# Graph network layer: gathered edge network, maximum per destination node, residual

A Trainium2 kernel in raw Bass, and a series of changes to it. Each change is traced through the code, then its result is given.

The edges are cut into chunks of 1024, eight for each of 128 partitions, and the engines work on pairs of chunks in a software pipeline. For each chunk the pool gathers seven of the eight source rows per partition from `h_dram` into a ring of 16 slots in `feat`, and the tensor engine with the DVE selects the eighth through one-hot keys. The tensor engine transposes the features and runs two layers in PSUM, with bias and rectification on the scalar engine. The DVE then scans for running maxima, the tensor engine places the last value of each destination by a one-hot product, and the DVE merges a window of 64 columns into `best`. Every handover between engines, and the reuse of every ring slot, is ordered by explicit semaphore counts, and a flag selects a slower path when the destinations do not fit the windows.

## The inputs

The reference program's inputs, by name, type and shape:

~~~text
x: float32 [12500, 32]
src: int32 [412500]
dst: int32 [412500]
edge_attr_32: float32 [412500, 32]
L0_gnn_W1: float32 [96, 64]
L0_gnn_b1: float32 [64]
L0_gnn_W2: float32 [64, 32]
L0_gnn_b2: float32 [32]
~~~

## The kernel

This version passes the check below. Parts that the changes do not touch are left out, as marked.

~~~python
from contextlib import ExitStack
import concourse.bass as bass
from concourse import mybir
F32 = mybir.dt.float32
F32R = mybir.dt.float32r
BF16 = mybir.dt.bfloat16
I32 = mybir.dt.int32
U32 = mybir.dt.uint32
ALU = mybir.AluOpType
ACT = mybir.ActivationFunctionType
AX = mybir.AxisListType
P = 128
Q = 4
COLS = 8
CE = P * COLS
RING = 8
FOUR = RING // 2
UNROLL = 2 * RING
TWO = 2
UP = UNROLL // TWO
IDX = 4 * RING
PRE = 5
GK = COLS - 1
SA = 14
SG = 7
ROUND = 1.5 * 2 ** 23
WIN = 64
ANY = P * Q
OUT_PART = 28
EPS = 1e-5
def gnn_layer(nc, x, src, dst, edge_attr, W1, b1, W2, b2, src_cols, dst_first, attr_rows, sel_rows, sel_cols, out):
    N, D = x.shape
    E = src.shape[0]
    HID = W1.shape[1]
    C = -(-E // CE)
    LAST = E - CE
    T = -(-N // P)
    TAIL = N - (T - 1) * P
    TG = -(-T // Q)
    NB = -(-C // P)
    NP_ROWS = T * P + WIN
    assert D == 32 and HID == 64 and W2.shape[1] == D and C % TWO == 1
    FULLP = N // T
    REST = N - FULLP * T
    assert FULLP < P and T == SA * SG
    CPAD = sel_rows.shape[0]
    SN = SA * D
    h_dram = nc.dram_tensor("h_rows", (N, D), F32, kind="Internal").ap()
    term_dram = nc.dram_tensor("term_rows", (NP_ROWS + 1, 2 * HID), F32, kind="Internal").ap()
    term_blocks = bass.AP(term_dram.tensor, 0, [[HID, 2], [2 * HID, NP_ROWS], [1, 2 * HID]])
    loc_dram = nc.dram_tensor("loc_rows", (2, C, ANY), BF16, kind="Internal").ap()
    keep_dram = nc.dram_tensor("keep_rows", (Q, C, 2 * P), BF16, kind="Internal").ap()
    key_dram = nc.dram_tensor("key_rows", (CPAD, P), F32, kind="Internal").ap()
    def rows_of(b):
        return min(P, C - b * P)
    ctx = ExitStack()
    with ctx:
        def sb(name, shape, dt=F32):
            return ctx.enter_context(nc.sbuf_tensor(name, shape, dt))
        def pb(name, shape=(P, 4 * P)):
            return ctx.enter_context(nc.psum_tensor(name, list(shape), F32))
        def sem(name):
            return ctx.enter_context(nc.semaphore(name))
# ... lines 64 to 126 left out
        shared = dst_rows[:].rearrange("p b e -> p (b e)")
        LOCS, KEEPS = RING * ANY // 2, RING * P
        loc_ring = shared[:, 0:LOCS].bitcast(BF16).rearrange("p (r e) -> p r e", e=ANY)
        keep_ring = shared[:, LOCS:LOCS + KEEPS].bitcast(BF16).rearrange("p (r n) -> p r n", n=2 * P)
        key_ring = shared[:, LOCS + KEEPS:LOCS + 2 * KEEPS].bitcast(F32).rearrange("p (r e) -> p r e", e=P)
        any_dst = loc_ring[0:1, 0:2, :].rearrange("p r e -> p (r e)").bitcast(I32)
        ps_feat = pb("ps_feat")
        ps_hid = pb("ps_hid", (P, 2, 4 * P))
        ps_val = pb("ps_val")
        ps_turned = pb("ps_turned")
        ps_picked = pb("ps_picked")
        ps_iota = pb("ps_iota")
        ps_spare = pb("ps_spare")
        ps_flag = ps_turned[:, 2 * P:3 * P]
        ps_sel = ps_spare[:, 0:SN]
        ps_made = [ps_val, ps_spare]
        end_bank = [ps_feat[:], ps_hid[:, 0, :], ps_turned[:], ps_picked[:]]
        ps_place = ps_iota[:, 0:WIN]
        iota_view = ps_place.unsqueeze(1).broadcast_to([P, TWO * COLS, WIN])
        key_place = ps_iota[:, WIN:WIN + SG]
        fin_bank = [ps_feat[:], ps_hid[:, 0, :], ps_val[:], ps_spare[:]]
        PIECES = [(0, FULLP // 16 * 16), (FULLP // 16 * 16, FULLP)]
        s_names = """const_ready root_ready blocks_ready w_in row_pad pads dst_in firsts_in x_win_in
            cent_done sq_done var_ready std_ready norm_step h_even_done h_stored
            base_step fall_done keep_staged end_staged half_ready end_turned end_kept loc_staged stage_pad zeros_ready term_stored
            chunk_begun feat_turned feat_t_ready edge_hot_ready hid_sum hid_ready val_sum val_ready
            best_half run_ready ends_turned ends_ready ends_split pick_ready best_done best_zero
            check_step worst_ready flag_turned flag_ready
            fin_turned fin_max fin_step out_ready out_done
            key_pad key_in key_step key_made key_out off_step table_ready hots_made sel_sum sel_step sel_ready
            any_in any_gather_begun any_turned any_t_ready any_hid_sum any_hid_ready
            any_val_sum any_val_ready any_begun any_zero any_done any_all_done"""
        S = {n: sem(n) for n in s_names.split()}
        s_gather = [sem(f"gathered{r}") for r in range(UNROLL)]
        s_idx = [sem(f"idx_in{n}") for n in range(IDX // RING)]
        s_keep = [sem(f"keep_in{n}") for n in range(2)]
        s_key = [sem(f"key_in{n}") for n in range(2)]
        s_aux = [sem(f"aux_in{n}") for n in range(2)]
        s_x = [sem(f"x_in{n}") for n in range(2)]
        s_hwin = [sem(f"h_win_in{n}") for n in range(4)]
        s_any_gather = [sem(f"any_gathered{q}") for q in range(Q)]
        s_staged_out = [sem(f"stage_out{n}") for n in range(2)]
        s_ht_turned, s_ht_out, s_term_made, s_term_out = (
            [sem(f"{n}{par}") for par in range(2)]
            for n in ("ht_turned", "ht_out", "term_made", "term_out"))
        SPLIT = NP_ROWS - 3 * T * D // 2
        halves = [(0, T // 2), (T // 2, T)]
        NPART = FULLP + 1
        part = Q * -(-TG // 4)
        h_parts = [(a, min(a + part, T)) for a in range(0, T, part)]
        out_parts = [(a, min(a + OUT_PART, T)) for a in range(0, T, OUT_PART)]
        PER_HALF = [16 * (sum(z > a for a, z in PIECES) + (REST > t0)) for t0, _ in halves]
        EVEN = sum(PER_HALF)
        attr = edge_attr.rearrange("e f -> (e f)")
        AW = 4 * P
        NBD = 4 + 2 + 2 + 2 * Q
        AUX = 16 * (2 + FOUR)
        NP, NG = -(-C // TWO), -(-C // FOUR)
        LOOPS = (NP - PRE) // UP
        TURN = 16 * GK
        def known(s):
            return isinstance(s, int)
        def later(i, n):
            return not known(i) or n > 0
        def steps(eng, step, after={}):
            for v in range(PRE):
                step(0, v)
                if v in after:
                    after[v]()
            with eng.Fori(0, LOOPS) as i:
                for u in range(UP):
                    step(i, PRE + u)
            for v in range(PRE + UP * LOOPS, NP):
                step(0, v)
        def wide(i, v):
            return min(TWO, C - TWO * v) if known(i) else TWO
        def is_chunk(i, c):
            return not known(i) or c < C
        def load_rows(eng, s, half, count):
            lo = FOUR * half
            hi = lo + count
            eng.dma_start(loc_ring[:, lo:hi, :].rearrange("p c e -> p (c e)"),
                          loc_dram[:, bass.ds(s, count), :].rearrange("r c e -> r (c e)").unsqueeze(1)
                          .broadcast_to([2, WIN, count * ANY])).then_inc(s_aux[half], 16)
            eng.dma_start(feat_t[2 * D:P, lo:hi, :].rearrange("p c e -> p (c e)"),
                          attr_rows[:, s * AW:(s + count) * AW] if known(s)
                          else attr_rows[:, bass.ds(s * AW, count * AW)]).then_inc(s_aux[half], 16)
        def any_steps(eng, any_step):
            with eng.Fori(0, E // ANY) as c:
                any_step(c, c * ANY)
            any_step(E // ANY, E - ANY)
        def even_dmas(dma, dram, tile, to_dram, t0, t1, done):
            for a, z in PIECES:
                if z > a:
                    d = dram[a * T:z * T, :].rearrange("(p t) d -> p t d", t=T)[:, t0:t1, :]
                    s_ = tile[a:z, t0:t1, :]
                    (dma(d, s_) if to_dram else dma(s_, d)).then_inc(done, 16)
            t1 = min(t1, REST)
            if t1 > t0:
                d = dram[FULLP * T + t0:FULLP * T + t1, :].rearrange("(p t) d -> p t d", p=1)
                s_ = tile[FULLP:FULLP + 1, t0:t1, :]
                (dma(d, s_) if to_dram else dma(s_, d)).then_inc(done, 16)
        def win_dmas(dma, dram, tile, to_dram, t0, t1, done):
            full = min(t1, T - 1)
            d = dram[t0 * P:full * P, :].rearrange("(t p) d -> p t d", p=P)
            s_ = tile[:, t0:full, :]
            (dma(d, s_) if to_dram else dma(s_, d)).then_inc(done, 16)
            if t1 == T:
                d = dram[(T - 1) * P:N, :]
                s_ = tile[0:TAIL, T - 1, :]
                (dma(d, s_) if to_dram else dma(s_, d)).then_inc(done, 16)
        def node_terms(eng, copy, par):
            groups = list(range(par, TG, 2))
            def take_turned(n):
                eng.wait_ge(s_ht_turned[par], n + 1)
                if n >= 2:
                    eng.wait_ge(s_term_made[par], n - 1)
                copy(turned_h[par][:, n % 2, :], ps_made[par][:, 0:P]).then_inc(s_ht_out[par], 1)
# ... lines 245 to 255 left out
        def _(sp):
# ... lines 257 to 260 left out
            def load_terms(s, half, count):
                for slot in range(FOUR):
                    first = sp.value_load(firsts[0:1, bass.ds(s + min(slot, count - 1), 1)], min_val=0, max_val=N - 1)
                    sp.dma_start(term_ring[:, FOUR * half + slot, :], term_blocks[:, bass.ds(first, WIN), :]
                                 ).then_inc(s_aux[half], 16)
            def load_keep(s, half, count):
                lo = FOUR * half
                hi = lo + count
                sp.dma_start(keep_ring[:, lo:hi, :].rearrange("p c n -> p (c n)"),
                             keep_dram[:, bass.ds(s, count), :].rearrange("q c n -> q (c n)").unsqueeze(1)
                             .broadcast_to([Q, D, count * 2 * P])).then_inc(s_keep[half], 16)
            def load_idx(at, turn):
                sp.dma_start(idx[:, RING * turn:RING * turn + RING, :].rearrange("p c k -> p (c k)"),
                             src_cols[:, at:at + RING * COLS] if known(at) else src_cols[:, bass.ds(at, RING * COLS)]
                             ).then_inc(s_idx[turn], 16)
            def load_key(s, half):
                sp.dma_start(key_ring[:, FOUR * half:FOUR * half + FOUR, :].rearrange("p c e -> p (c e)"),
                             key_dram[bass.ds(s, FOUR), :].rearrange("c e -> (c e)").unsqueeze(0)
                             .broadcast_to([P, FOUR * P])).then_inc(s_key[half], 16)
# ... lines 280 to 344 left out
            def group(i, g):
                if is_chunk(i, FOUR * g + 3 * FOUR):
                    sp.wait_ge(S["hots_made"], i * UNROLL + 2 * g + 4)
                    load_key(i * (UNROLL * 2) + FOUR * g + 3 * FOUR, (g + 1) % 2)
                sp.wait_ge(S["hid_sum"], i * UNROLL + 2 * g + 2)
                if g % 2 == 0 and is_chunk(i, FOUR * g + 3 * RING):
                    load_idx(i * (UNROLL * 2 * COLS) + (FOUR * g + 3 * RING) * COLS, (g // 2 + 3) % 4)
                count = min(FOUR, C - FOUR * (g + 2)) if known(i) else FOUR
                load_terms(i * (UNROLL * 2) + FOUR * g + 2 * FOUR, g % 2, count)
                sp.wait_ge(S["run_ready"], i * UNROLL + 2 * g + 2)
                load_keep(i * (UNROLL * 2) + FOUR * g + 2 * FOUR, g % 2, count)
            with sp.Fori(0, (NG - 2) // 8) as i:
                for g in range(8):
                    group(i, g)
            for g in range((NG - 2) // 8 * 8, NG - 2):
                group(0, g)
            sp.wait_ge(S["best_done"], 1)
            sp.wait_ge(S["flag_ready"], 1)
            with sp.If(sp.value_load(flag[0:1, 0:1], min_val=0, max_val=1)):
                def any_step(c, at):
                    sp.wait_ge(S["any_done"], c + 1)
                    for r in range(2):
                        sp.dma_start(any_feat[:, r, 1, :, :],
                                     attr[bass.ds(at * D, ANY * D)].rearrange("(p r a k) -> p r a k", p=P, r=2, a=2)
                                     [:, r, :, :]).then_inc(S["any_in"], 16)
                    for n, vec in enumerate((src, dst)):
                        sp.dma_start(any_idx[:, n, :], vec[bass.ds(at, ANY)].rearrange("(p q) -> p q", q=Q)
                                     ).then_inc(S["any_in"], 16)
                    sp.dma_start(any_dst, dst[bass.ds(at, ANY)].rearrange("(a e) -> a e", a=1)
                                 ).then_inc(S["any_in"], 16)
# ... lines 375 to 380 left out
        def _(pool):
            nc.gpsimd.memset(ident[:], 0.0).then_inc(S["const_ready"], 1)
            pool.wait_ge(S["const_ready"], 1)
            nc.gpsimd.affine_select(out=ident[:], in_=ident[:], compare_op=ALU.not_equal, fill=1.0, base=0,
                                    pattern=[[-1, P]], channel_multiplier=1).then_inc(S["const_ready"], 1)
            nc.gpsimd.iota(iota_i[:], pattern=[[1, WIN]], base=1, channel_multiplier=0).then_inc(S["const_ready"], 1)
            nc.gpsimd.iota(place_i[:], pattern=[[0, 1]], base=0, channel_multiplier=1).then_inc(S["const_ready"], 1)
            nc.gpsimd.iota(key_i[:], pattern=[[1, SG]], base=0, channel_multiplier=SG).then_inc(S["const_ready"], 1)
            nc.gpsimd.iota(off_i[:], pattern=[[1, SA]], base=0, channel_multiplier=0).then_inc(S["const_ready"], 1)
            pool.wait_ge(S["blocks_ready"], 2)
            for a in range(2):
                for z, row in enumerate((0, 2 * D)):
                    k = 2 * D * z + D * a
                    pool.dma_start(w1_blk[k:k + D, HID * a:HID * a + HID], W1[row:row + D, :]).then_inc(S["w_in"], 16)
                pool.dma_start(w2_blk[HID * a:HID * a + HID, D * a:D * a + D], W2).then_inc(S["w_in"], 16)
                pool.dma_start(b1_col[HID * a:HID * a + HID, :], b1.rearrange("(p a) -> p a", a=1)).then_inc(S["w_in"], 16)
            pool.wait_ge(S["pads"], 1)
            for t in range(Q):
                pool.dma_start(w1_dst[D * t:D * t + D, t, :], W1[D:2 * D, :]).then_inc(S["w_in"], 16)
                pool.dma_start(b2_col[D * t:D * t + D, :], b2.rearrange("(p a) -> p a", a=1)).then_inc(S["w_in"], 16)
            pool.wait_ge(S["h_stored"], EVEN)
            def step(i, c):
                slot = c % UNROLL
                if c % RING == 0:
                    pool.wait_ge(s_idx[c // RING % 4], i * 16 + (c // IDX * 16 + 16))
                if c % TWO == 0 and (not known(i) or c >= UNROLL):
                    pool.wait_ge(S["feat_turned"], i * UNROLL + ((c - UNROLL) // TWO + 1))
                pool.sem_inc(S["chunk_begun"], 1)
                for k in range(GK):
                    nc.gpsimd.indirect_dma_start(
                        feat[:, slot, k, :], None, h_dram,
                        bass.IndirectOffsetOnAxis(ap=idx[:, c % IDX, k:k + 1].bitcast(U32), axis=0),
                    ).then_inc(s_gather[slot], 16)
            begin = UNROLL + (C - UNROLL) % IDX
            for c in range(begin):
                step(0, c)
            with pool.Fori(0, (C - begin) // IDX) as i:
                for u in range(IDX):
                    step(i, begin + u)
            pool.wait_ge(S["flag_ready"], 1)
            with pool.If(pool.value_load(flag[0:1, 0:1], min_val=0, max_val=1)):
                def any_step(c, at):
                    pool.wait_ge(S["any_in"], c * 80 + 80)
                    pool.sem_inc(S["any_gather_begun"], 1)
                    for q in range(Q):
                        for n, to in enumerate((any_feat[:, q // 2, 0, q % 2, :], any_dst_h[:, D * q:D * q + D])):
                            nc.gpsimd.indirect_dma_start(
                                to, None, h_dram,
                                bass.IndirectOffsetOnAxis(ap=any_idx[:, n, q:q + 1].bitcast(U32), axis=0),
                            ).then_inc(s_any_gather[q], 16)
                any_steps(pool, any_step)
            pool.wait_ge(S["x_win_in"], 32)
            for i, (a, z) in enumerate(out_parts):
                pool.wait_ge(S["fin_step"], i + 1)
                if z == T:
                    nc.gpsimd.tensor_add(result[0:TAIL, T - 1, :], result[0:TAIL, T - 1, :], x_even[0:TAIL, T - 1, :])
# ... lines 437 to 440 left out
        def _(pe):
            pe.wait_ge(S["const_ready"], 2)
            pe.wait_ge(S["w_in"], 16 * NBD)
            def turn_h(g):
                for n, (a, z) in enumerate(h_parts):
                    if a == Q * g:
                        pe.wait_ge(s_hwin[n], 32 if z == T else 16)
                if g >= 2:
                    pe.wait_ge(s_ht_out[g % 2], g // 2)
                pe.transpose(ps_made[g % 2][:, 0:P], h_win[:, Q * g:Q * g + Q, :].rearrange("p t d -> p (t d)"),
                             ident[:]).then_inc(s_ht_turned[g % 2], 1)
            def turn_features(i, v):
                n = wide(i, v)
                pe.wait_ge(S["sel_ready"], i * UNROLL + TWO * v + n)
                for c in range(TWO * v, TWO * v + n):
                    slot = c % UNROLL
                    pe.wait_ge(s_gather[slot], i * TURN + (c // UNROLL * TURN + TURN))
                    for b in range(2):
                        to = 2 * P * (c % TWO) + P * b
                        mm = pe.transpose(ps_feat[:, to:to + P],
                                          feat[:, slot, Q * b:Q * b + Q, :].rearrange("p q d -> p (q d)"), ident[:])
                mm.then_inc(S["feat_turned"], 1)
            for g in range(2):
                turn_h(g)
            pe.wait_ge(S["half_ready"], 1)
            for b in range(NB):
# ... lines 467 to 470 left out
                for k in range(COLS):
                    mm = pe.matmul(end_bank[b % 2 * 2 + k // Q][:, P * (k % Q):P * (k % Q) + r],
                                   end_stage[0:r, b % 2, :].rearrange("r (p k) -> r k p", k=COLS)[:, k, :],
                                   ident_half[0:r, 0:r], start=True, stop=True)
                mm.then_inc(S["end_turned"], 1)
            for g in range(TG):
                pe.wait_ge(s_ht_out[g % 2], g // 2 + 1)
                if g >= 2:
                    pe.wait_ge(s_term_out[g % 2], g // 2)
                pe.matmul(ps_made[g % 2][:, 2 * P:4 * P], turned_h[g % 2][:, g // 2 % 2, :],
                          w1_dst[:].rearrange("p t k -> p (t k)"), start=True, stop=True
                          ).then_inc(s_term_made[g % 2], 1)
                if g + 2 < TG:
                    turn_h(g + 2)
            def select(i, c):
                pe.wait_ge(S["hots_made"], i * UP + c // TWO + 1)
                if not known(i) or c > 0:
                    pe.wait_ge(S["sel_step"], i * UNROLL + c)
                for g in range(SG):
                    for half in range(2):
                        mm = pe.matmul(ps_sel, key_hot[:, c // TWO % 2, g, P * (c % TWO):P * (c % TWO) + P],
                                       table[half][:, g, :], start=(g == 0 and half == 0),
                                       stop=(g == SG - 1 and half == 1))
                mm.then_inc(S["sel_sum"], 1)
            def first_layer(i, v):
                pe.wait_ge(S["edge_hot_ready"], i * UP + v + 1)
                pe.wait_ge(S["feat_t_ready"], i * UP + v + 1)
                for c in range(wide(i, v)):
                    slot = (TWO * v + c) % RING
                    pe.matmul(ps_hid[:, c, :], w1_blk[:], feat_t[:, slot, :], start=True, stop=False,
                              skip_group_check=True)
                    mm = pe.matmul(ps_hid[:, c, :], term_ring[:, slot, :], edge_hot[:, c, :],
                                   start=False, stop=True, skip_group_check=True)
                mm.then_inc(S["hid_sum"], 1)
            def second_layer(i, v):
                n = wide(i, v)
                pe.wait_ge(S["hid_ready"], i * UP + v + 1)
                for r in range(2):
                    mm = pe.matmul(ps_val[HID * r:HID * r + HID, 0:n * 2 * P], w2_blk[:], hidden[:, 0:n, r, :],
                                   start=True, stop=True, skip_group_check=True)
                mm.then_inc(S["val_sum"], 1)
            def turn_ends(i, v):
                if not later(i, v):
                    pe.wait_ge(S["check_step"], 7)
                pe.wait_ge(S["run_ready"], i * UP + v + 1)
                for c in range(wide(i, v)):
                    for b in range(2):
                        to = 2 * P * c + P * b
                        mm = pe.transpose(ps_turned[:, to:to + P], running[:, c, b, :], ident[:])
                mm.then_inc(S["ends_turned"], 1)
            def pick_ends(i, v):
                pe.wait_ge(S["ends_split"], i * UP + v + 1)
                for c in range(wide(i, v)):
                    for b in range(2):
                        for half in range(2):
                            mm = pe.matmul(ps_picked[:, Q * WIN * c:Q * WIN * c + Q * WIN], ends[half][:, c, b, :],
                                           end_hot[:, c, Q * b:Q * b + Q, :].rearrange("p q n -> p (q n)"),
                                           start=(b == 0 and half == 0), stop=(b == 1 and half == 1))
                mm.then_inc(S["pick_ready"], 1)
            def step(i, v):
                if later(i, v):
                    first_layer(i, v - 1)
                if later(i, v - 1):
                    turn_ends(i, v - 2)
                turn_features(i, v)
                if is_chunk(i, TWO * v + 2):
                    select(i, TWO * v + 2)
                if later(i, v):
                    second_layer(i, v - 1)
                if later(i, v - 1):
                    pick_ends(i, v - 2)
                if is_chunk(i, TWO * v + 3):
                    select(i, TWO * v + 3)
            def turn_worst():
                pe.wait_ge(S["worst_ready"], 1)
                pe.transpose(ps_flag[0:1, :], worst[:], ident[:]).then_inc(S["flag_turned"], 1)
            for par in range(2):
                pe.wait_ge(s_term_out[par], (TG + 1 - par) // 2)
            pe.wait_ge(S["table_ready"], 2)
            for c in range(TWO):
                select(0, c)
            steps(pe, step, {1: turn_worst})
            first_layer(0, NP - 1)
            turn_ends(0, NP - 2)
            second_layer(0, NP - 1)
            pick_ends(0, NP - 2)
            turn_ends(0, NP - 1)
            pick_ends(0, NP - 1)
            pe.wait_ge(S["flag_ready"], 1)
            with pe.If(pe.value_load(flag[0:1, 0:1], min_val=0, max_val=1)):
                def any_step(c, at):
                    for q in range(Q):
                        pe.wait_ge(s_any_gather[q], c * 32 + 32)
                    for k in range(2):
                        pe.transpose(ps_feat[:, P * k:P * k + P],
                                     any_feat[:, k, :, :, :].rearrange("p z a d -> p (z a d)"), ident[:])
                    pe.transpose(ps_turned[:, 0:P], any_dst_h[:], ident[:]).then_inc(S["any_turned"], 1)
                    pe.wait_ge(S["any_t_ready"], c * 2 + 2)
                    for k in range(2):
                        pe.matmul(ps_hid[:, 0, P * k:P * k + P], w1_blk[:], feat_t[:, 0, P * k:P * k + P],
                                  start=True, stop=False, skip_group_check=True)
                        mm = pe.matmul(ps_hid[:, 0, P * k:P * k + P],
                                       w1_dst[:, 2 * k:2 * k + 2, :].rearrange("p t k -> p (t k)"), running[:, 0, 0, :],
                                       start=False, stop=True, skip_group_check=True)
                    mm.then_inc(S["any_hid_sum"], 1)
                    pe.wait_ge(S["any_hid_ready"], c + 1)
                    for k in range(2):
                        mm = pe.matmul(ps_val[HID * k:HID * k + HID, 0:P], w2_blk[:],
                                       hidden[:, 0, 0, P * k:P * k + P], start=True, stop=True, skip_group_check=True)
                    mm.then_inc(S["any_val_sum"], 1)
                any_steps(pe, any_step)
                pe.wait_ge(S["any_all_done"], 1)
            pe.wait_ge(S["best_done"], 1)
            for g in range(TG):
                if g >= len(fin_bank):
                    pe.wait_ge(S["fin_max"], g - len(fin_bank) + 1)
                bank = fin_bank[g % len(fin_bank)]
                for t in range(Q * g, min(Q * g + Q, T)):
                    mm = pe.transpose(bank[:, P * (t % Q):P * (t % Q) + P], best[:, P * t:P * t + P], ident[:])
                mm.then_inc(S["fin_turned"], 1)
        @block.scalar
        def _(act):
# ... lines 593 to 600 left out
            nc.scalar.copy(table[0][:].rearrange("p g (f a) -> p g a f", f=D),
                           h_even.rearrange("p (g a) f -> p g a f", a=SA)).then_inc(S["table_ready"], 1)
            act.wait_ge(S["base_step"], 3)
            for b in range(NB):
# ... lines 605 to 607 left out
                for half in range(2):
                    mm = nc.scalar.activation(
                        loc_stage[0:r, b % 2, :].rearrange("r (a c b p) -> r b p c a", a=2, b=2, c=2)[:, half, :, :, :],
                        dst_rows[0:r, b, ANY * half:ANY * half + ANY].rearrange("r (p c a) -> r p c a", c=2, a=2),
                        ACT.Identity, bias=base[0:r, 1, b:b + 1])
                mm.then_inc(S["loc_staged"], 1)
            for b in range(NB):
                r = rows_of(b)
# ... lines 616 to 622 left out
            def rectify(i, v):
                n = wide(i, v)
                act.wait_ge(S["hid_sum"], i * UP + v + 1)
                nc.scalar.activation(hidden[:, 0:n, :, :].rearrange("p c r n -> p c (r n)"), ps_hid[:, 0:n, :], ACT.Relu,
                                     bias=b1_col[:, 0:1]).then_inc(S["hid_ready"], 1)
                if v % 2:
                    s = FOUR * (v // 2 + 2)
                    if not known(i):
                        load_rows(act, i * UNROLL + s, v // 2 % 2, FOUR)
                    elif s < C:
                        load_rows(act, s, v // 2 % 2, min(FOUR, C - s))
            def take_ends(i, v):
                n = wide(i, v)
                act.wait_ge(S["ends_turned"], i * UP + v + 1)
                nc.scalar.copy(ends[0][:, 0:n, :, :].rearrange("p c b n -> p (c b n)"), ps_turned[:, 0:2 * P * n]
                               ).then_inc(S["ends_ready"], 1)
            def take_features(i, v):
                n, slot = wide(i, v), TWO * v % RING
                act.wait_ge(S["feat_turned"], i * UP + v + 1)
                for r in range(2):
                    mm = nc.scalar.copy(feat_t[0:2 * D, slot:slot + n, 2 * P * r:2 * P * r + 2 * P],
                                        ps_feat[2 * D * r:2 * D * r + 2 * D, 0:2 * P * n]
                                        .rearrange("p (c e) -> p c e", c=n))
                mm.then_inc(S["feat_t_ready"], 1)
            def add_bias(i, v):
                n = wide(i, v)
                act.wait_ge(S["val_sum"], i * UP + v + 1)
                nc.scalar.activation(ps_val[:, 0:2 * P * n], ps_val[:, 0:2 * P * n], ACT.Identity, bias=b2_col[:, 0:1]
                                     ).then_inc(S["val_ready"], 1)
            def step(i, v):
                if later(i, v):
                    rectify(i, v - 1)
                if later(i, v - 1):
                    take_ends(i, v - 2)
                take_features(i, v)
                if later(i, v):
                    add_bias(i, v - 1)
# ... lines 660 to 670 left out
                def any_step(c, at):
                    act.wait_ge(S["any_turned"], c + 1)
                    nc.scalar.copy(feat_t[:, 0, 0:2 * P], ps_feat[:, 0:2 * P]).then_inc(S["any_t_ready"], 1)
                    nc.scalar.copy(running[:, 0, 0, :], ps_turned[:, 0:P]).then_inc(S["any_t_ready"], 1)
                    act.wait_ge(S["any_hid_sum"], c + 1)
                    nc.scalar.activation(hidden[:, 0, 0, :], ps_hid[:, 0, 0:2 * P],
                                         ACT.Relu, bias=b1_col[:, 0:1]).then_inc(S["any_hid_ready"], 1)
                    act.wait_ge(S["any_val_sum"], c + 1)
                    nc.scalar.activation(running[:, 1, 0, :], ps_val[:, 0:P], ACT.Identity,
                                         bias=b2_col[:, 0:1]).then_inc(S["any_val_ready"], 1)
                any_steps(act, any_step)
        @block.vector
        def _(dve):
# ... lines 684 to 750 left out
            for b in range(NB):
# ... lines 752 to 779 left out
                for half in range(2):
                    lo = ANY * half
                    mm = nc.vector.scalar_tensor_tensor(
# ... lines 783 to 785 left out
                        op0=ALU.subtract, op1=ALU.mult)
                mm.then_inc(S["end_staged"], 1)
            nc.vector.tensor_reduce(places[:, 0, :], dst_rows[:, :, 0:Q], AX.X, ALU.min).then_inc(S["check_step"], 1)
            nc.vector.tensor_reduce(places[:, 1, :], dst_rows[:, :, CE - Q:CE], AX.X,
                                    ALU.max).then_inc(S["check_step"], 1)
            dve.wait_ge(S["check_step"], 2)
            nc.vector.tensor_tensor(places[:, 0, :], base[:, 0, :], places[:, 0, :],
                                    ALU.subtract).then_inc(S["check_step"], 1)
            nc.vector.tensor_tensor(places[:, 1, :], places[:, 1, :], base[:, 0, :],
                                    ALU.subtract).then_inc(S["check_step"], 1)
            dve.wait_ge(S["check_step"], 4)
            nc.vector.tensor_scalar(places[:, 1, :], places[:, 1, :], WIN - 1.0, None,
                                    ALU.subtract).then_inc(S["check_step"], 1)
            dve.wait_ge(S["check_step"], 5)
            nc.vector.tensor_reduce(wrong[:, NB:NB + 2], places[:], AX.X, ALU.max).then_inc(S["check_step"], 1)
            dve.wait_ge(S["check_step"], 6)
            nc.vector.tensor_reduce(worst[:], wrong[:], AX.X, ALU.max).then_inc(S["worst_ready"], 1)
            dve.wait_ge(S["const_ready"], 6)
# ... lines 804 to 810 left out
            def scan(i, v):
                n, slot = wide(i, v), TWO * v % RING
                if v % 2 == 0:
                    dve.wait_ge(s_keep[v // 2 % 2], i * 32 + (v // 4 * 16 + 16))
                dve.wait_ge(S["val_ready"], i * UP + v + 1)
                nc.vector.tensor_tensor_scan(running[:, 0:n, :, :].rearrange("p c b n -> p (c b n)"),
                                             keep_ring[:, slot:slot + n, :].rearrange("p c n -> p (c n)"),
                                             ps_val[:, 0:2 * P * n], 0.0, ALU.mult, ALU.max).then_inc(S["run_ready"], 1)
            def place_edges(i, v):
                n, slot = wide(i, v), TWO * v % RING
                if v % 2 == 0:
                    dve.wait_ge(s_aux[v // 2 % 2], i * (2 * AUX) + (v // 4 * AUX + AUX))
                if later(i, v):
                    dve.wait_ge(S["hid_sum"], i * UP + v)
                nc.vector.tensor_scalar(edge_hot[:, 0:n, :], loc_ring[:, slot:slot + n, :], place[:, 0:1], None,
                                        ALU.is_equal).then_inc(S["edge_hot_ready"], 1)
            def place_keys(i, v):
                slot = TWO * v % RING
                if v % 2 == 0:
                    dve.wait_ge(s_key[v // 2 % 2], i * 32 + (v // 4 * 16 + 16))
                nc.vector.tensor_tensor(
                    key_hot[:, v % 2, :, :],
                    key_ring[:, slot:slot + TWO, :].rearrange("p c e -> p (c e)").unsqueeze(1)
                    .broadcast_to([P, SG, TWO * P]),
                    key_place.unsqueeze(2).broadcast_to([P, SG, TWO * P]),
                    ALU.is_equal).then_inc(S["hots_made"], 1)
            def take_selected(i, c):
                if known(i) and c % TWO:
                    dve.wait_ge(S["sel_ready"], c)
                dve.wait_ge(S["sel_sum"], i * UNROLL + c + 1)
                nc.vector.scalar_tensor_tensor(
                    out=sel_tmp[:].rearrange("p (f a) -> p f a", a=SA),
                    in0=off_place[:].unsqueeze(1).broadcast_to([P, D, SA]),
                    scalar=offset[:, bass.ds(i * UNROLL + c, 1)],
                    in1=ps_sel.rearrange("p (f a) -> p f a", a=SA),
                    op0=ALU.is_equal, op1=ALU.mult).then_inc(S["sel_step"], 1)
                dve.wait_ge(S["sel_step"], i * UNROLL + c + 1)
                nc.vector.tensor_reduce(feat[:, c % UNROLL, GK, :], sel_tmp[:].rearrange("p (f a) -> p f a", a=SA),
                                        AX.X, ALU.add).then_inc(S["sel_ready"], 1)
            def place_ends(i, v):
                n, c = wide(i, v), TWO * v
                nc.vector.tensor_tensor(
                    end_hot[:, 0:n, :, :].rearrange("p c k n -> p (c k) n"), iota_view[:, 0:n * COLS, :],
                    (end_all[:, c:c + n, :] if known(i) else end_all[:, bass.ds(i * UNROLL + c, n), :])
                    .rearrange("p c k -> p (c k)").unsqueeze(2).broadcast_to([P, n * COLS, WIN]), ALU.is_equal)
            def split_ends(i, v):
                n = wide(i, v)
                dve.wait_ge(S["ends_ready"], i * UP + v + 1)
                flat = [ends[half][:, 0:n, :, :].rearrange("p c b n -> p (c b n)") for half in range(2)]
                nc.vector.tensor_tensor(flat[1], ps_turned[:, 0:2 * P * n], flat[0].bitcast(F32), ALU.subtract
                                        ).then_inc(S["ends_split"], 1)
            def keep_best(i, v):
                n = wide(i, v)
                dve.wait_ge(S["pick_ready"], i * UP + v + 1)
                if not later(i, v):
                    dve.wait_ge(S["best_zero"], 1)
                for c in range(n):
                    at = dve.value_load(firsts[0:1, bass.ds(i * UNROLL + TWO * v + c, 1)], min_val=0, max_val=N - 1)
                    if c > 0:
                        dve.wait_ge(S["best_half"], i * UP + v + 1)
                    for q in range(Q):
                        col = best[D * q:D * q + D, bass.ds(at, WIN)]
                        to = Q * WIN * c + WIN * q
                        mm = nc.vector.tensor_tensor(col, ps_picked[D * q:D * q + D, to:to + WIN], col, ALU.max)
                    if c == 0 and n > 1:
                        mm.then_inc(S["best_half"], 1)
                if known(i) and v == NP - 1:
                    mm.then_inc(S["best_done"], 1)
            def step(i, v):
                if later(i, v - 1):
                    scan(i, v - 2)
                    place_ends(i, v - 2)
                    split_ends(i, v - 2)
                place_edges(i, v)
                if is_chunk(i, TWO * v + 2):
                    take_selected(i, TWO * v + 2)
                if is_chunk(i, TWO * v + 4):
                    place_keys(i, v + 2)
                if later(i, v - 1):
                    keep_best(i, v - 2)
                if is_chunk(i, TWO * v + 3):
                    take_selected(i, TWO * v + 3)
                if known(i) and v == 1:
                    dve.wait_ge(S["term_stored"], 16 * (1 + len(h_parts)))
                    nc.vector.memset(term_stage, 0.0).then_inc(S["best_zero"], 1)
            def check():
                dve.wait_ge(S["flag_turned"], 1)
                nc.vector.tensor_reduce(flag_f[:], ps_flag[0:1, :], AX.X, ALU.max).then_inc(S["check_step"], 1)
                dve.wait_ge(S["check_step"], 7)
                nc.vector.tensor_scalar(flag[:], flag_f[:], 0.0, None, ALU.is_gt).then_inc(S["flag_ready"], 1)
            dve.wait_ge(S["const_ready"], 7)
            dve.wait_ge(S["off_step"], 5)
            dve.wait_ge(S["end_kept"], 2 * NB)
            dve.wait_ge(S["firsts_in"], 16)
            for v in range(2):
                place_keys(0, v)
            for c in range(TWO):
                take_selected(0, c)
            steps(dve, step, {1: check})
            scan(0, NP - 2)
            place_ends(0, NP - 2)
            split_ends(0, NP - 2)
            keep_best(0, NP - 2)
            scan(0, NP - 1)
            place_ends(0, NP - 1)
            split_ends(0, NP - 1)
            keep_best(0, NP - 1)
            dve.wait_ge(S["best_done"], 1)
            dve.wait_ge(S["flag_ready"], 1)
            with dve.If(dve.value_load(flag[0:1, 0:1], min_val=0, max_val=1)):
# ... lines 921 to 923 left out
                def any_step(c, at_):
                    dve.wait_ge(S["any_in"], c * 80 + 80)
                    dve.wait_ge(S["any_val_ready"], c + 1)
                    dve.sem_inc(S["any_begun"], 1)
                    with dve.Fori(0, P) as p:
                        for q in range(Q):
                            at = dve.value_load(any_dst[0:1, bass.ds(p * Q + q, 1)], min_val=0, max_val=N - 1)
                            col = best[D * q:D * q + D, bass.ds(at, 1)]
                            nc.vector.tensor_tensor(col, col, running[D * q:D * q + D, 1, 0, bass.ds(p, 1)], ALU.max)
                        dve.drain()
                    dve.sem_inc(S["any_done"], 1)
# ... lines 935 to 947 left out
_OUT = "out_dram"
def kernel(x, src, dst, edge_attr_32, L0_gnn_W1, L0_gnn_b1, L0_gnn_W2, L0_gnn_b2):
# ... lines 950 to 967 left out
    for name, a in given.items():
        a = np.ascontiguousarray(a)
        arrays[name + "_in"] = a
        aps[name] = nc.dram_tensor(name + "_in", a.shape, mybir.dt.from_np(a.dtype), kind="ExternalInput").ap()
    aps["out"] = nc.dram_tensor(_OUT, arrays["x_in"].shape, F32, kind="ExternalOutput").ap()
# ... lines 973 to 976 left out
~~~

## The check

Each version is built for the chip and then run in the instruction-level simulator with its race detector on. The run must end, and the outputs must be finite and agree with the reference within bounds. A version can fail by a data race (a PSUM bank conflict among them), a semaphore race, a deadlock, NaN or inf, wrong values, a read of memory that it has not written, or a refusal by the build. The simulator fills memory that was never written with NaN and refuses most reads of bytes that still belong to an earlier tile.

## Change 1, to the kernel above

This one passes the check and is taken as given; some later changes start from it.

~~~diff
--- before.py
+++ after.py
@@ -399,6 +399,20 @@
                 pool.dma_start(w1_dst[D * t:D * t + D, t, :], W1[D:2 * D, :]).then_inc(S["w_in"], 16)
                 pool.dma_start(b2_col[D * t:D * t + D, :], b2.rearrange("(p a) -> p a", a=1)).then_inc(S["w_in"], 16)
             pool.wait_ge(S["h_stored"], EVEN)
+            def follow(i, v, n):
+                if n == 0 and (not known(i) or v >= 2):
+                    pool.wait_ge(S["run_ready"], i * UNROLL + v - 1)
+                elif n == 3:
+                    pool.wait_ge(S["edge_hot_ready"], i * UNROLL + v + 1)
+                elif n == 6:
+                    pool.wait_ge(S["sel_ready"], i * IDX + TWO * v + 3)
+                elif n == 9:
+                    pool.wait_ge(S["hots_made"], i * UNROLL + v + 3)
+                elif n == 11:
+                    pool.wait_ge(S["sel_ready"], i * IDX + TWO * v + 4)
+                else:
+                    return
+                pool.sem_inc(S["followed"], 1)
             def step(i, c):
                 slot = c % UNROLL
                 if c % RING == 0:
~~~

## Change 2, to the kernel above

~~~diff
--- before.py
+++ after.py
@@ -150,7 +150,7 @@
             cent_done sq_done var_ready std_ready norm_step h_even_done h_stored
             base_step fall_done keep_staged end_staged half_ready end_turned end_kept loc_staged stage_pad zeros_ready term_stored
             chunk_begun feat_turned feat_t_ready edge_hot_ready hid_sum hid_ready val_sum val_ready
-            best_half run_ready ends_turned ends_ready ends_split pick_ready best_done best_zero
+            run_ready ends_turned ends_ready ends_split pick_ready best_done best_zero
             check_step worst_ready flag_turned flag_ready
             fin_turned fin_max fin_step out_ready out_done
             key_pad key_in key_step key_made key_out off_step table_ready hots_made sel_sum sel_step sel_ready
@@ -835,8 +835,6 @@
                     key_place.unsqueeze(2).broadcast_to([P, SG, TWO * P]),
                     ALU.is_equal).then_inc(S["hots_made"], 1)
             def take_selected(i, c):
-                if known(i) and c % TWO:
-                    dve.wait_ge(S["sel_ready"], c)
                 dve.wait_ge(S["sel_sum"], i * UNROLL + c + 1)
                 nc.vector.scalar_tensor_tensor(
                     out=sel_tmp[:].rearrange("p (f a) -> p f a", a=SA),
@@ -866,14 +864,10 @@
                     dve.wait_ge(S["best_zero"], 1)
                 for c in range(n):
                     at = dve.value_load(firsts[0:1, bass.ds(i * UNROLL + TWO * v + c, 1)], min_val=0, max_val=N - 1)
-                    if c > 0:
-                        dve.wait_ge(S["best_half"], i * UP + v + 1)
                     for q in range(Q):
                         col = best[D * q:D * q + D, bass.ds(at, WIN)]
                         to = Q * WIN * c + WIN * q
                         mm = nc.vector.tensor_tensor(col, ps_picked[D * q:D * q + D, to:to + WIN], col, ALU.max)
-                    if c == 0 and n > 1:
-                        mm.then_inc(S["best_half"], 1)
                 if known(i) and v == NP - 1:
                     mm.then_inc(S["best_done"], 1)
             def step(i, v):
~~~

The change removes the semaphore `best_half` with its wait and increment in `keep_best`, and the wait on `sel_ready` in `take_selected`. Two things are to be checked: whether the second chunk's updates of `best` are ordered after the first chunk's writes to overlapping columns, and whether `sel_tmp` is overwritten only after the previous `tensor_reduce` has read it.

In `keep_best` each chunk issues four `tensor_tensor` instructions, one per `q`, that read and write `best[D * q:D * q + D, bass.ds(at, WIN)]`. Two chunks share columns when their `firsts` lie fewer than 64 apart. Without `best_half`, only the DVE queue separates a write from the next read for the same `q`. Three instructions lie between them; the Trainium skill's page "VectorE: DVE Perf Modes" measures one as enough on a chip, but the race detector wants a semaphore. This fault starts at `v == 2`, so the next one is met first.

Before `steps`, `take_selected(0, 0)` writes `sel_tmp`, and its `tensor_reduce` then reads it and increments `sel_ready`. `take_selected(0, 1)` now waits only for `sel_sum` at 2 before it writes `sel_tmp`. That comes from `select(0, 1)`, which waited for `sel_step` at 1, an increment by the first `scalar_tensor_tensor`, one instruction ahead of the reduce.

No link of this chain includes the reduce. The second write to `sel_tmp` is unordered with that read, which is a data race.

Verdict: it fails with a data race.

Result: the version failed with a data race.

~~~text
RaceCondition: Single-core race (core 0)
WRITE(sel_tmp) without proper synchronization with prior op READ(sel_tmp) which is DVE instruction #106, but this WRITE is only synchronized with DVE instructions through #105.
Prior Instruction I-4686 : DVE TensorReduce wait:S[sel_step]>=1 out=[dt.float32@feat_set+224:[[4096, 128], [1, 32]]] in=[dt.float32@sel_tmp_set:[[448, 128], [14, 32], [1, 14]]] op=AluOpType.add axis=AxisListType.X  update:S[sel_ready]++1
[cut]
~~~

## Change 3, on top of change 1

This one passes the check and is taken as given; a later change starts from it.

~~~diff
--- before.py
+++ after.py
@@ -149,7 +149,7 @@
         s_names = """const_ready root_ready blocks_ready w_in row_pad pads dst_in firsts_in x_win_in
             cent_done sq_done var_ready std_ready norm_step h_even_done h_stored
             base_step fall_done keep_staged end_staged half_ready end_turned end_kept loc_staged stage_pad zeros_ready term_stored
-            chunk_begun feat_turned feat_t_ready edge_hot_ready hid_sum hid_ready val_sum val_ready
+            chunk_begun followed feat_turned feat_t_ready edge_hot_ready hid_sum hid_ready val_sum val_ready
             best_half run_ready ends_turned ends_ready ends_split pick_ready best_done best_zero
             check_step worst_ready flag_turned flag_ready
             fin_turned fin_max fin_step out_ready out_done
@@ -407,9 +407,9 @@
                 elif n == 6:
                     pool.wait_ge(S["sel_ready"], i * IDX + TWO * v + 3)
                 elif n == 9:
-                    pool.wait_ge(S["hots_made"], i * UNROLL + v + 3)
-                elif n == 11:
                     pool.wait_ge(S["sel_ready"], i * IDX + TWO * v + 4)
+                elif n == 11 and (not known(i) or v >= 2):
+                    pool.wait_ge(S["best_half"], i * UNROLL + v - 1)
                 else:
                     return
                 pool.sem_inc(S["followed"], 1)
~~~

## Change 4, to the kernel above

~~~diff
--- before.py
+++ after.py
@@ -21,6 +21,8 @@
 IDX = 4 * RING
 PRE = 5
 GK = COLS - 1
+LANES = 4
+NEAR = 2
 SA = 14
 SG = 7
 ROUND = 1.5 * 2 ** 23
@@ -149,7 +151,7 @@
         s_names = """const_ready root_ready blocks_ready w_in row_pad pads dst_in firsts_in x_win_in
             cent_done sq_done var_ready std_ready norm_step h_even_done h_stored
             base_step fall_done keep_staged end_staged half_ready end_turned end_kept loc_staged stage_pad zeros_ready term_stored
-            chunk_begun feat_turned feat_t_ready edge_hot_ready hid_sum hid_ready val_sum val_ready
+            chunk_begun paced feat_turned feat_t_ready edge_hot_ready hid_sum hid_ready val_sum val_ready
             best_half run_ready ends_turned ends_ready ends_split pick_ready best_done best_zero
             check_step worst_ready flag_turned flag_ready
             fin_turned fin_max fin_step out_ready out_done
@@ -183,7 +185,7 @@
         AUX = 16 * (2 + FOUR)
         NP, NG = -(-C // TWO), -(-C // FOUR)
         LOOPS = (NP - PRE) // UP
-        TURN = 16 * GK
+        TURN = 16 // LANES * GK
         def known(s):
             return isinstance(s, int)
         def later(i, n):
@@ -407,10 +409,15 @@
                     pool.wait_ge(S["feat_turned"], i * UNROLL + ((c - UNROLL) // TWO + 1))
                 pool.sem_inc(S["chunk_begun"], 1)
                 for k in range(GK):
+                    at = GK * c + k
+                    if at >= NEAR:
+                        pool.wait_ge(s_gather[(at - NEAR) % LANES],
+                                     i * (IDX * TURN) + 16 * ((at - NEAR) // LANES + 1))
+                        pool.sem_inc(S["paced"], 1)
                     nc.gpsimd.indirect_dma_start(
                         feat[:, slot, k, :], None, h_dram,
                         bass.IndirectOffsetOnAxis(ap=idx[:, c % IDX, k:k + 1].bitcast(U32), axis=0),
-                    ).then_inc(s_gather[slot], 16)
+                    ).then_inc(s_gather[at % LANES], 16)
             begin = UNROLL + (C - UNROLL) % IDX
             for c in range(begin):
                 step(0, c)
@@ -454,7 +461,8 @@
                 pe.wait_ge(S["sel_ready"], i * UNROLL + TWO * v + n)
                 for c in range(TWO * v, TWO * v + n):
                     slot = c % UNROLL
-                    pe.wait_ge(s_gather[slot], i * TURN + (c // UNROLL * TURN + TURN))
+                    for at in range(GK * c + GK - LANES, GK * c + GK):
+                        pe.wait_ge(s_gather[at % LANES], i * (UNROLL * TURN) + 16 * (at // LANES + 1))
                     for b in range(2):
                         to = 2 * P * (c % TWO) + P * b
                         mm = pe.transpose(ps_feat[:, to:to + P],
~~~

The change spreads the gathers' completions over `LANES` semaphores of `s_gather` and makes the pool await the gather `NEAR` places earlier before issuing each one from number `NEAR` on. Two things are to be checked: whether the pool's awaited count identifies that earlier gather, in the loop as before it, and whether the four waits in `turn_features` cover all `GK` gathers of the chunk.

Gather number `at = GK * c + k` adds 16 to lane `at % LANES`. Before issuing it when `at >= NEAR`, the pool awaits lane `(at - NEAR) % LANES` at `16 * ((at - NEAR) // LANES + 1)`, the lane's total after gather `at - 2`. Gathers up to `at - 1` have been issued by then, and the lane's next user is `at + 2`, so only gather `at - 2` can complete that count. Each lane thus carries one gather at a time. A pool turn covers 32 chunks, which are 224 gathers, 56 per lane, a rise of 896. `TURN` is 28 and `IDX * TURN` is 896, so the count names the same gather inside the loop.

`turn_features` awaits gathers 7c + 3 to 7c + 6, one on each lane. Gathers 7c, 7c + 1 and 7c + 2 were the previous users of the lanes of 7c + 4, 7c + 5 and 7c + 6, so those totals include them. A tensor engine turn covers 16 chunks, 28 gathers per lane, a rise of 448, which is `UNROLL * TURN`. All seven gathers have landed before the transposes read `feat`.

Verdict: it passes the check.

Result: the version passed the check.

## Change 5, on top of change 3

~~~diff
--- before.py
+++ after.py
@@ -21,6 +21,7 @@
 IDX = 4 * RING
 PRE = 5
 GK = COLS - 1
+LEAD = 2
 SA = 14
 SG = 7
 ROUND = 1.5 * 2 ** 23
@@ -133,18 +134,18 @@
         ps_feat = pb("ps_feat")
         ps_hid = pb("ps_hid", (P, 2, 4 * P))
         ps_val = pb("ps_val")
-        ps_turned = pb("ps_turned")
         ps_picked = pb("ps_picked")
         ps_iota = pb("ps_iota")
-        ps_spare = pb("ps_spare")
-        ps_flag = ps_turned[:, 2 * P:3 * P]
-        ps_sel = ps_spare[:, 0:SN]
-        ps_made = [ps_val, ps_spare]
-        end_bank = [ps_feat[:], ps_hid[:, 0, :], ps_turned[:], ps_picked[:]]
+        ps_spare = [pb(f"ps_spare{n}") for n in range(2)]
+        ps_turned = ps_val
+        ps_flag = ps_picked[:, 2 * P:3 * P]
+        ps_sel = [bank[:, 0:SN] for bank in ps_spare]
+        ps_made = [ps_val, ps_spare[0]]
+        end_bank = [ps_feat[:], ps_hid[:, 0, :], ps_hid[:, 1, :], ps_picked[:]]
         ps_place = ps_iota[:, 0:WIN]
         iota_view = ps_place.unsqueeze(1).broadcast_to([P, TWO * COLS, WIN])
         key_place = ps_iota[:, WIN:WIN + SG]
-        fin_bank = [ps_feat[:], ps_hid[:, 0, :], ps_val[:], ps_spare[:]]
+        fin_bank = [ps_feat[:], ps_hid[:, 0, :], ps_val[:], ps_spare[0][:]]
         PIECES = [(0, FULLP // 16 * 16), (FULLP // 16 * 16, FULLP)]
         s_names = """const_ready root_ready blocks_ready w_in row_pad pads dst_in firsts_in x_win_in
             cent_done sq_done var_ready std_ready norm_step h_even_done h_stored
@@ -421,6 +422,8 @@
                     pool.wait_ge(S["feat_turned"], i * UNROLL + ((c - UNROLL) // TWO + 1))
                 pool.sem_inc(S["chunk_begun"], 1)
                 for k in range(GK):
+                    if c >= TWO * LEAD or not known(i):
+                        follow(i, c // TWO - LEAD, c % TWO * GK + k)
                     nc.gpsimd.indirect_dma_start(
                         feat[:, slot, k, :], None, h_dram,
                         bass.IndirectOffsetOnAxis(ap=idx[:, c % IDX, k:k + 1].bitcast(U32), axis=0),
@@ -498,11 +501,11 @@
                     turn_h(g + 2)
             def select(i, c):
                 pe.wait_ge(S["hots_made"], i * UP + c // TWO + 1)
-                if not known(i) or c > 0:
-                    pe.wait_ge(S["sel_step"], i * UNROLL + c)
+                if not known(i) or c >= TWO:
+                    pe.wait_ge(S["sel_step"], i * UNROLL + c - 1)
                 for g in range(SG):
                     for half in range(2):
-                        mm = pe.matmul(ps_sel, key_hot[:, c // TWO % 2, g, P * (c % TWO):P * (c % TWO) + P],
+                        mm = pe.matmul(ps_sel[c % TWO], key_hot[:, c // TWO % 2, g, P * (c % TWO):P * (c % TWO) + P],
                                        table[half][:, g, :], start=(g == 0 and half == 0),
                                        stop=(g == SG - 1 and half == 1))
                 mm.then_inc(S["sel_sum"], 1)
@@ -524,8 +527,6 @@
                                    start=True, stop=True, skip_group_check=True)
                 mm.then_inc(S["val_sum"], 1)
             def turn_ends(i, v):
-                if not later(i, v):
-                    pe.wait_ge(S["check_step"], 7)
                 pe.wait_ge(S["run_ready"], i * UP + v + 1)
                 for c in range(wide(i, v)):
                     for b in range(2):
@@ -533,6 +534,8 @@
                         mm = pe.transpose(ps_turned[:, to:to + P], running[:, c, b, :], ident[:])
                 mm.then_inc(S["ends_turned"], 1)
             def pick_ends(i, v):
+                if not later(i, v):
+                    pe.wait_ge(S["check_step"], 7)
                 pe.wait_ge(S["ends_split"], i * UP + v + 1)
                 for c in range(wide(i, v)):
                     for b in range(2):
@@ -561,13 +564,12 @@
             for par in range(2):
                 pe.wait_ge(s_term_out[par], (TG + 1 - par) // 2)
             pe.wait_ge(S["table_ready"], 2)
-            for c in range(TWO):
+            for c in range(2 * TWO):
                 select(0, c)
             steps(pe, step, {1: turn_worst})
-            first_layer(0, NP - 1)
             turn_ends(0, NP - 2)
+            pick_ends(0, NP - 2)
             second_layer(0, NP - 1)
-            pick_ends(0, NP - 2)
             turn_ends(0, NP - 1)
             pick_ends(0, NP - 1)
             pe.wait_ge(S["flag_ready"], 1)
@@ -849,14 +851,14 @@
                     key_place.unsqueeze(2).broadcast_to([P, SG, TWO * P]),
                     ALU.is_equal).then_inc(S["hots_made"], 1)
             def take_selected(i, c):
-                if known(i) and c % TWO:
-                    dve.wait_ge(S["sel_ready"], c)
+                if c % TWO or known(i) and c > 0:
+                    dve.wait_ge(S["sel_ready"], i * UNROLL + c)
                 dve.wait_ge(S["sel_sum"], i * UNROLL + c + 1)
                 nc.vector.scalar_tensor_tensor(
                     out=sel_tmp[:].rearrange("p (f a) -> p f a", a=SA),
                     in0=off_place[:].unsqueeze(1).broadcast_to([P, D, SA]),
                     scalar=offset[:, bass.ds(i * UNROLL + c, 1)],
-                    in1=ps_sel.rearrange("p (f a) -> p f a", a=SA),
+                    in1=ps_sel[c % TWO].rearrange("p (f a) -> p f a", a=SA),
                     op0=ALU.is_equal, op1=ALU.mult).then_inc(S["sel_step"], 1)
                 dve.wait_ge(S["sel_step"], i * UNROLL + c + 1)
                 nc.vector.tensor_reduce(feat[:, c % UNROLL, GK, :], sel_tmp[:].rearrange("p (f a) -> p f a", a=SA),
@@ -894,16 +896,17 @@
                 if later(i, v - 1):
                     scan(i, v - 2)
                     place_ends(i, v - 2)
-                    split_ends(i, v - 2)
                 place_edges(i, v)
                 if is_chunk(i, TWO * v + 2):
                     take_selected(i, TWO * v + 2)
-                if is_chunk(i, TWO * v + 4):
-                    place_keys(i, v + 2)
+                if later(i, v - 1):
+                    split_ends(i, v - 2)
+                if is_chunk(i, TWO * v + 3):
+                    take_selected(i, TWO * v + 3)
+                if is_chunk(i, TWO * v + 6):
+                    place_keys(i, v + 3)
                 if later(i, v - 1):
                     keep_best(i, v - 2)
-                if is_chunk(i, TWO * v + 3):
-                    take_selected(i, TWO * v + 3)
                 if known(i) and v == 1:
                     dve.wait_ge(S["term_stored"], 16 * (1 + len(h_parts)))
                     nc.vector.memset(term_stage, 0.0).then_inc(S["best_zero"], 1)
@@ -920,6 +923,7 @@
                 place_keys(0, v)
             for c in range(TWO):
                 take_selected(0, c)
+            place_keys(0, 2)
             steps(dve, step, {1: check})
             scan(0, NP - 2)
             place_ends(0, NP - 2)
~~~

The change calls `follow` before gathers, places `ps_turned` in the bank of `ps_val`, gives `ps_sel` two banks, and reorders work around `steps`. Two things are to be checked: whether the tensor engine issues each `select` and `first_layer` exactly once across prologue, `step` and epilogue, and whether `second_layer` overwrites `ps_val` only after `take_ends` and `split_ends` have read `ps_turned`.

The prologue `for c in range(2 * TWO):` calls `select` for chunks 0 to 3. `step` still calls `select(i, TWO * v + 2)` and `select(i, TWO * v + 3)`, so `v = 0` issues chunks 2 and 3 again. The repeat for chunk 2 writes `ps_spare[0]` after `hots_made` at 2 and `sel_step` at 1; `turn_features` ahead of it asks for `sel_ready` at 2. `take_selected(0, 2)` reads the same bank once `sel_sum` is 3, which the prologue's copy supplies. No wait orders that read against the repeated matmuls. The Trainium skill's page "PSUM — Partial Sum Buffer" says that such accesses collide without arbitration.

The epilogue also lost `first_layer(0, NP - 1)`, while `step` stops at pair `NP - 2`. `hid_sum` then never reaches `NP`, and `second_layer(0, NP - 1)` starves.

At the second place, `second_layer(i, v - 1)` precedes `pick_ends(i, v - 2)` and awaits only `hid_ready`, which `rectify` gives before `take_ends` reads `ps_turned`. The shared bank can be overwritten unread from `v = 2`. The conflict in `ps_spare[0]` comes earlier, at `v = 0`.

Verdict: it fails with a data race.

Result: the version failed with a data race.

~~~text
PsumBankConflict: PSUM bank conflict (core 0): DVE READ(ps_spare0) and the earlier PE WRITE(ps_spare0) both use PSUM bank 6, partitions 0-31, and nothing orders them: the earlier instruction is PE instruction #143 and engine DVE is only synchronized with PE instructions through #124. Two engines may not access one 2048-byte PSUM bank within the same 32-partition quadrant at the same time, reads included and whether or not their bytes overlap (here partitions 0-127 on PE and 0-127 on DVE): the bank is one single-ported RAM per partition and the hardware does not arbitrate. On trn2 the NEFF runs to completion and NRT reports TRAINIUM_NC_ERROR_TYPE_PSUM_COLLISION (NRT_EXEC_COMPLETED_WITH_ERR, code 1004), a colliding read can return corrupted data and a colliding Activation or DVE write is mostly dropped; measured for every pairing of a PE write, an Activation read or write and a DVE read or write in one block, clean across quadrants and across banks. Order the two with a semaphore wait, or put them on different banks. (neuron-cc's scheduler fences such pairs, in a pass concourse does not run; Tile serializes the accesses to each PSUM bank.)
[cut]
~~~

## Change 6, on top of change 1

~~~diff
--- before.py
+++ after.py
@@ -21,6 +21,7 @@
 IDX = 4 * RING
 PRE = 5
 GK = COLS - 1
+LEAD = 2
 SA = 14
 SG = 7
 ROUND = 1.5 * 2 ** 23
@@ -149,7 +150,7 @@
         s_names = """const_ready root_ready blocks_ready w_in row_pad pads dst_in firsts_in x_win_in
             cent_done sq_done var_ready std_ready norm_step h_even_done h_stored
             base_step fall_done keep_staged end_staged half_ready end_turned end_kept loc_staged stage_pad zeros_ready term_stored
-            chunk_begun feat_turned feat_t_ready edge_hot_ready hid_sum hid_ready val_sum val_ready
+            chunk_begun followed feat_turned feat_t_ready edge_hot_ready hid_sum hid_ready val_sum val_ready
             best_half run_ready ends_turned ends_ready ends_split pick_ready best_done best_zero
             check_step worst_ready flag_turned flag_ready
             fin_turned fin_max fin_step out_ready out_done
@@ -421,6 +422,8 @@
                     pool.wait_ge(S["feat_turned"], i * UNROLL + ((c - UNROLL) // TWO + 1))
                 pool.sem_inc(S["chunk_begun"], 1)
                 for k in range(GK):
+                    if c >= TWO * LEAD or not known(i):
+                        follow(i, c // TWO - LEAD, c % TWO * GK + k)
                     nc.gpsimd.indirect_dma_start(
                         feat[:, slot, k, :], None, h_dram,
                         bass.IndirectOffsetOnAxis(ap=idx[:, c % IDX, k:k + 1].bitcast(U32), axis=0),
~~~

The change declares the semaphore `followed`, adds `LEAD`, and has the pool call `follow` before each gather from chunk `TWO * LEAD` on. Two things are to be checked: whether each count that `follow` awaits is reached without a gather the pool has yet to issue, and whether the factors `i * UNROLL` and `i * IDX` match those semaphores' rise per loop turn.

`follow` receives `v = c // TWO - LEAD`, so the pool stands at chunk 2v + 4 or 2v + 5 with all gathers through chunk 2v + 3 issued. The awaited counts come from the DVE's step `v`: `run_ready` at v - 1 from `scan`, `edge_hot_ready` at v + 1 from `place_edges`, `sel_ready` at 2v + 3 and 2v + 4 from `take_selected`, and `hots_made` at v + 3 from `place_keys`, two having been made before `steps`. These depend on the tensor engine through its step `v`, whose newest gather wait is `turn_features(i, v)` for chunks 2v and 2v + 1. Both are already issued, so no circle forms. The cases 9 and 11 arise only at chunk 2v + 5, so the `is_chunk` tests for 2v + 4 and 2v + 3 are true and the increments exist.

A pool turn covers 32 chunks, or 16 pairs. `run_ready`, `edge_hot_ready` and `hots_made` rise once per pair, 16 in a turn, which is `UNROLL`. `sel_ready` rises once per chunk, 32 in a turn, which is `IDX`. Each wait keeps naming the same step in every turn.

Verdict: it passes the check.

Result: the version passed the check.
